# A change to a kernel

A Trainium2 kernel in Tile. Each change is traced through the code before it is run; then its result is given, and at the end why.

## The inputs

From the reference program:

~~~python
kernel_name = 'mk_adj_preln_d2_adj_512_d2737d'
def setup_inputs(seed: int = 0):
    np.random.seed(seed)
    _w = jnp.asarray
    def _rec_inputs():
        import jax
        import jax.numpy as jnp
        _gk = jax.random.key(seed)
        x = 7.22e-05 + 1 * jax.random.normal(jax.random.fold_in(_gk, 1), (64, 256, 512), jnp.float32)
        _a = jax.random.bernoulli(jax.random.fold_in(_gk, 2), 0.03125, (256, 256))
        _af = _a.astype(jnp.float32)
        adj = _af
        return x, adj
    x, adj = _rec_inputs()
    def _L0_gnn_setup():
        import jax, jax.numpy as jnp
        import numpy as np
        B, N, D = (8, 2048, 512)
        key = jax.random.key(seed)
        k1, k2, k3, k4, k5 = jax.random.split(key, 5)
        neuron_states = jax.random.normal(k1, (B, N, D), dtype=jnp.float32)
        adjacency = jax.random.randint(k2, (N, N), 0, 2).astype(jnp.float32)
        scale = 1.0 / np.sqrt(D)
        Wq = jax.random.normal(k3, (D, D), dtype=jnp.float32) * scale
        Wk = jax.random.normal(k4, (D, D), dtype=jnp.float32) * scale
        Wv = jax.random.normal(k5, (D, D), dtype=jnp.float32) * scale
        return {'neuron_states': neuron_states, 'adjacency': adjacency, 'Wq': Wq, 'Wk': Wk, 'Wv': Wv}
    _L0_gnn_all = _L0_gnn_setup()
    _L0_gnn_in = {k: v for k, v in _L0_gnn_all.items() if k in ('Wq', 'Wk', 'Wv', )}
    del _L0_gnn_all
    def _L1_gnn_setup():
        import jax, jax.numpy as jnp
        import numpy as np
        B, N, D, O = (8, 4096, 512, 512)
        key = jax.random.key(seed)
        k1, k2, k3, k4 = jax.random.split(key, 4)
        x = jax.random.normal(k1, (B, N, D), dtype=jnp.float32)
        adj = jax.random.uniform(k2, (N, N), dtype=jnp.float32)
        weight = jax.random.normal(k3, (D, O), dtype=jnp.float32) * 0.02
        bias = jax.random.normal(k4, (O,), dtype=jnp.float32) * 0.02
        return {'x': x, 'adj': adj, 'weight': weight, 'bias': bias}
    _L1_gnn_all = _L1_gnn_setup()
    _L1_gnn_in = {k: v for k, v in _L1_gnn_all.items() if k in ('weight', 'bias', )}
    del _L1_gnn_all
    return {
        "x": x,
        "adj": adj,
        "L0_gnn_Wq": _L0_gnn_in["Wq"],
        "L0_gnn_Wk": _L0_gnn_in["Wk"],
        "L0_gnn_Wv": _L0_gnn_in["Wv"],
        "L1_gnn_weight": _L1_gnn_in["weight"],
        "L1_gnn_bias": _L1_gnn_in["bias"],
    }
~~~

## The kernel

This version passes the check below.

~~~python
from contextlib import ExitStack
import concourse.bass as bass
import concourse.tile as tile
from concourse import mybir
from concourse.bass import ts
from concourse.masks import make_identity
from concourse._compat import with_exitstack
F32 = mybir.dt.float32
F32R = mybir.dt.float32r
I32 = mybir.dt.int32
AF = mybir.ActivationFunctionType
ALU = mybir.AluOpType
EngineType = mybir.EngineType
EPS = 1e-5
@with_exitstack
def kernel_body(
    ctx: ExitStack,
    tc: tile.TileContext,
    x: bass.AP,
    adj: bass.AP,
    wq: bass.AP,
    wk: bass.AP,
    wv: bass.AP,
    weight: bass.AP,
    bias: bass.AP,
    out: bass.AP,
):
    nc = tc.nc
    P = 128
    B, N, D = x.shape
    DC = D // P
    NC = N // P
    NB = 2
    TC = NB * NC
    T = NB * N
    NP = B // NB
    HD = D // 2
    HT_ = T // 2
    HC = DC // 2
    S = 32
    xs = x.rearrange("(i b) (c p) d -> i p b c d", b=NB, p=P)
    outs = out.rearrange("(i b) (c p) d -> i p b c d", b=NB, p=P)
    const = ctx.enter_context(tc.tile_pool(name="const", bufs=1))
    twice = ctx.enter_context(tc.tile_pool(name="twice", bufs=2))
    work = ctx.enter_context(tc.tile_pool(name="work", bufs=1))
    whole = ctx.enter_context(tc.tile_pool(name="whole", bufs=2))
    small = ctx.enter_context(tc.tile_pool(name="small", bufs=3))
    ps_m = ctx.enter_context(tc.tile_pool(name="ps_m", bufs=8, space=bass.MemoryType.PSUM))
    X, H, HL, G, GS, V, R, H2, Y = ({} for _ in range(9))
    ring = [const.tile([P, NB, NC, D], F32, name=f"x_ring{n}") for n in range(5)]
    blocks = const.tile([P, TC, DC, P], F32, name="blocks")
    def load(i):
        X[i] = ring[i % len(ring)]
        nc.sync.dma_start(out=X[i], in_=xs[i])
    wq_sb = work.tile([P, DC, D], F32, tag="g", name="wq_sb")
    wk_sb = work.tile([P, DC, D], F32, tag="v", name="wk_sb")
    wv_sb = work.tile([P, DC, D], F32, tag="yt", name="wv_sb")
    adj_sb = const.tile([P, NC, N], F32, name="adj_sb")
    w_sb = const.tile([P, DC, D], F32, name="w_sb")
    bias_bc = const.tile([P, D], F32, name="bias_bc")
    nc.gpsimd.dma_start(out=adj_sb, in_=adj.rearrange("(c p) n -> p c n", p=P))
    for e in range(DC):
        nc.sync.dma_start(out=wq_sb[:, e], in_=wq[e * P : (e + 1) * P, :])
        nc.scalar.dma_start(out=wk_sb[:, e], in_=wk[e * P : (e + 1) * P, :])
    ident = const.tile([P, P], F32, name="ident")
    make_identity(nc, ident)
    ones = const.tile([P, 1], F32, name="ones")
    nc.gpsimd.memset(ones, 1.0)
    warm = const.tile([P, P], F32, name="warm")
    nc.gpsimd.memset(warm, 0.0)
    load(0)
    nc.sync.dma_start(out=wv_sb, in_=wv.rearrange("(c p) d -> p c d", p=P))
    load(1)
    load(2)
    nc.sync.dma_start(out=w_sb, in_=weight.rearrange("(c p) d -> p c d", p=P))
    load(3)
    load(4)
    nc.gpsimd.dma_start(
        out=bias_bc, in_=bass.AP(tensor=bias.tensor, offset=bias.offset, ap=[[0, P], [1, D]])
    )
    def flat(t):
        return t.rearrange("p b c d -> p (b c) d")
    def right_blocks(w):
        return lambda j, k: w[:, j * HC : (j + 1) * HC, k * HD : (k + 1) * HD]
    def right_operands(b, t):
        sub = nc.vector.tensor_sub
        steps = [
            lambda: sub(t[1], b(1, 1), b(0, 1)),
            lambda: sub(b(0, 1), b(0, 1), b(0, 0)),
            lambda: sub(t[0], b(1, 1), b(0, 1)),
            lambda: sub(t[2], b(1, 0), t[0]),
        ]
        return {1: b(0, 0), 2: b(1, 0), 3: b(1, 1), 4: t[2], 5: b(0, 1), 6: t[0], 7: t[1]}, steps
    def weight_operands(w, name):
        t = const.tile([P, 3, HC, HD], F32, name=f"{name}_t")
        return right_operands(right_blocks(w), [t[:, n] for n in range(3)])
    def run(steps):
        for step in steps:
            step()
    def left_blocks(at):
        return lambda i, j: at[:, j * HC : (j + 1) * HC, i]
    def left_operands(pool, at, tag, i):
        s = pool.tile([P, 3, HC, HT_], F32, tag=tag, name=f"{tag}_{i}")
        a = left_blocks(at)
        v = nc.vector
        steps = [
            lambda: v.tensor_sub(s[:, 0], a(0, 0), a(1, 0)),
            lambda: v.tensor_add(a(1, 0), a(1, 0), a(1, 1)),
            lambda: v.tensor_sub(s[:, 1], a(1, 0), a(0, 0)),
            lambda: v.tensor_sub(s[:, 2], a(0, 1), s[:, 1]),
        ]
        return (
            {1: a(0, 0), 2: a(0, 1), 3: s[:, 2], 4: a(1, 1), 5: a(1, 0), 6: s[:, 1], 7: s[:, 0]},
            steps,
        )
    def winograd(product, take, side={}, early=False):
        bank_a = ps_m.tile([P, 512], F32, tag="pm", name="bank_a")
        bank_c = ps_m.tile([P, 512], F32, tag="pm", name="bank_c")
        bank_b = ps_m.tile([P, 512], F32, tag="pm", name="bank_b")
        order = [
            (bank_a, 1, True, 0, 0, True),
            (bank_c, 5, True, 1, 1, True),
            (bank_a, 6, False, 0, 1, True),
            (bank_c, 3, False, 0, 1, False),
            (bank_a, 7, False, 1, 1, False),
            (bank_b, 2, True, 0, 0, False),
            (bank_a, 4, False, 1, 0, True),
        ]
        if early:
            order.insert(1, order.pop(5))
        for at, (bank, n, start, i, k, first) in enumerate(order):
            product(bank, n, start)
            take(i, k, bank, first)
            for work_item in side.get(at, ()):
                work_item()
    def product_tokens_moving(left, right):
        def product(bank, n, start):
            for e in range(HC):
                for d in range(HC):
                    nc.tensor.matmul(
                        bank[:, e * HT_ : (e + 1) * HT_], right[n][:, d, ts(e, P)], left[n][:, d, :],
                        start=(start and e == 0 and d == 0), stop=(d == HC - 1),
                        skip_group_check=True,
                    )
        return product
    def product_weights_moving(left, right):
        def product(bank, n, start):
            for b in range(NB):
                for d in range(HC):
                    nc.tensor.matmul(
                        bank[:, b * HD : (b + 1) * HD], left[n][:, d, ts(b, P)], right[n][:, d, :],
                        start=(start and b == 0 and d == 0), stop=(d == HC - 1),
                        skip_group_check=True,
                    )
        return product
    def product_of_tokens(left, right):
        def product(bank, n, start):
            for b in range(NB):
                for d in range(HC):
                    nc.tensor.matmul(
                        bank[:, ts(b, P)], right[n][:, d, ts(b, P)], left[n][:, d, ts(b, P)],
                        start=(start and b == 0 and d == 0), stop=(d == HC - 1),
                        skip_group_check=True,
                    )
        return product
    def norm(src):
        st = small.tile([P, TC, 6], F32, tag="st", name="st")
        mv = small.tile([P, TC, 2], F32, tag="mv", name="mv")
        rs = small.tile([P, TC], F32, tag="rs", name="rs")
        nb = small.tile([P, TC], F32, tag="nb", name="nb")
        def chunk(c):
            nc.vector.bn_stats(st[:, c, :], src[:, c, :])
            nc.vector.bn_aggr(mv[:, c, :], st[:, c, :])
        def root():
            nc.vector.tensor_scalar(rs, mv[:, :, 1], 0.0, EPS, op0=ALU.max, op1=ALU.add)
            nc.scalar.activation(rs, rs, AF.Sqrt)
        def end():
            nc.vector.reciprocal(rs, rs)
            nc.vector.scalar_tensor_tensor(nb, mv[:, :, 0], -1.0, rs, op0=ALU.mult, op1=ALU.mult)
        def relu(dst, c):
            nc.scalar.activation(
                dst, src[:, c, :], AF.Relu, bias=nb[:, c : c + 1], scale=rs[:, c : c + 1]
            )
        return [(lambda c=c: chunk(c)) for c in range(TC)], root, end, relu
    def ln0(i):
        if i == 0:
            H[i] = blocks.rearrange("p c d e -> p c (d e)")
        else:
            H[i] = work.tile([P, TC, D], F32, tag="h", name=f"h_{i}")
        h = H[i]
        chunks, root, end, relu = norm(flat(X[i]))
        return chunks, root, end, [(lambda c=c: relu(h[:, c, :], c)) for c in range(TC)]
    def new_ht(i):
        return twice.tile([P, DC, NC, NB * P], F32, tag="ht", name=f"ht_{i}")
    def transposes_by_matmul(i):
        h, ht = H.pop(i), new_ht(i)
        for d in range(DC):
            pt = ps_m.tile([P, T], F32, tag="pm", name="pt")
            for half in range(NC):
                for b in range(NB):
                    nc.tensor.transpose(
                        pt[:, ts(half * NB + b, P)], h[:, b * NC + half, ts(d, P)], ident
                    )
            nc.scalar.copy(ht[:, d].rearrange("p h t -> p (h t)"), pt)
        HL[i], sums = left_operands(twice, ht, "hs", i)
        return sums
    def place_blocks(i):
        h = H.pop(i)
        hv = h.rearrange("p c (d e) -> p c d e", e=P)
        for j in range(P // S):
            for k in range(P // S):
                nc.sync.dma_start(
                    out=blocks[ts(j, S), :, :, ts(k, S)], in_=hv[ts(k, S), :, :, ts(j, S)]
                )
    def transpose_blocks(i):
        ht = new_ht(i)
        by_half = blocks.rearrange("p (b h) d n -> p b h d n", b=NB)
        def step(d, half):
            nc.vector.transpose(
                ht[:, d, half].rearrange("p (b n) -> p b n", b=NB), by_half[:, :, half, d]
            )
        HL[i], sums = left_operands(twice, ht, "hs", i)
        return [(lambda d=d, k=k: step(d, k)) for d in range(DC) for k in range(NC)], sums
    def project_g(i, side={}):
        g = work.tile([P, DC, NC, HT_], F32, tag="g", name=f"g_{i}")
        def take(t, k, bank, first):
            dst = g[:, k * HC : (k + 1) * HC, t, :]
            src = bank.rearrange("p (e t) -> p e t", e=HC)
            if first:
                nc.scalar.copy(dst, src)
            else:
                nc.vector.tensor_add(dst, src, dst)
        winograd(product_tokens_moving(HL[i], m_right), take, side)
        t = work.tile([P, 3, HC, HT_], F32, tag="gt", name=f"gt_{i}")
        G[i], GS[i] = right_operands(
            lambda j, k: g[:, j * HC : (j + 1) * HC, k], [t[:, n] for n in range(3)]
        )
    def project_v(i, side={}, tag="v"):
        V[i] = work.tile([P, NB, NC, D], F32, tag=tag, name=f"v_{i}")
        def take(t, k, bank, first):
            dst = V[i][:, :, t, k * HD : (k + 1) * HD]
            src = bank.rearrange("p (b e) -> p b e", b=NB)
            if first:
                nc.scalar.copy(dst, src)
            else:
                nc.vector.tensor_add(dst, src, dst)
        winograd(product_weights_moving(HL[i], wv_right), take, side)
    def scores(i, side={}):
        left, right = HL.pop(i), G.pop(i)
        rel = work.tile([P, NB, NC, N], F32, tag="rel", name=f"rel_{i}")
        placed = work.tile([P, NB, NC, NC, P], F32, tag="placed", name=f"placed_{i}")
        turned = work.tile([P, NB, NC, NC, P], F32, tag="turned", name=f"turned_{i}")
        square = work.tile([P, N], F32, tag="square", name=f"square_{i}")
        rn = small.tile([P, NB, NC], F32, tag="rn", name="rn")
        R[i] = turned
        def take(t, k, bank, first):
            dst = rel[:, :, k, ts(t, P)]
            src = bank[:, :HT_].rearrange("p (b m) -> p b m", b=NB)
            if first:
                nc.scalar.copy(dst, src)
            else:
                nc.vector.tensor_add(dst, src, dst)
        def mask(k):
            nc.vector.tensor_mul(
                rel[:, :, k], rel[:, :, k], adjt_sb[:, k : k + 1, :].to_broadcast([P, NB, N])
            )
        def square_sum(b, k):
            nc.scalar.activation(square, rel[:, b, k], AF.Square, accum_out=rn[:, b, k : k + 1])
        def root():
            nc.scalar.activation(rn, rn, AF.Sqrt)
        def inverse():
            nc.vector.reciprocal(rn, rn)
        def scale(b, k):
            nc.scalar.activation(rel[:, b, k], rel[:, b, k], AF.Copy, scale=rn[:, b, k : k + 1])
        def place():
            rv = rel.rearrange("p b k (t m) -> p (b k t) m", m=P)
            pv = placed.rearrange("p b k t n -> p (b k t) n")
            for j in range(P // S):
                for k in range(P // S):
                    nc.sync.dma_start(out=pv[ts(j, S), :, ts(k, S)], in_=rv[ts(k, S), :, ts(j, S)])
        def turn(b, k):
            nc.vector.transpose(turned[:, b, :, k], placed[:, b, k])
        def each(f):
            return [(lambda b=b, k=k: f(b, k)) for k in range(NC) for b in range(NB)]
        winograd(product_of_tokens(left, right), take, side)
        return (
            [lambda: mask(0), lambda: mask(1)], each(square_sum), root, inverse, each(scale), place,
            each(turn),
        )
    def attend(i, side={}):
        rel, v, xt = R.pop(i), flat(V.pop(i)), flat(X[i])
        for b in range(NB):
            for n in range(NC):
                c = b * NC + n
                pm = ps_m.tile([P, 512], F32, tag="pm", name="pu")
                for m in range(NC):
                    nc.tensor.matmul(
                        pm[:, :D], rel[:, b, m, n], v[:, b * NC + m, :],
                        start=(m == 0), stop=(m == NC - 1),
                    )
                nc.vector.tensor_add(xt[:, c, :], pm[:, :D], xt[:, c, :])
                run(side.get(c, ()))
    def ln1(i, exact):
        xt = flat(X[i])
        chunks, root, end, relu = norm(xt)
        H2[i] = work.tile([P, 2, TC, D], F32R if exact else F32, tag="h2", name=f"h2_{i}")
        dst, whole_h = H2[i], {}
        if not exact:
            H2[i] = dst[:, 0]
        def relu_bias(c):
            if exact:
                whole_h[c] = whole.tile([P, D], F32, tag="h2c", name="h2c")
            relu(whole_h[c] if exact else dst[:, 0, c, :], c)
            nc.gpsimd.tensor_tensor(xt[:, c, :], xt[:, c, :], bias_bc, ALU.add)
        def upper(c):
            if exact:
                nc.scalar.copy(dst[:, 0, c, :], whole_h[c])
        def lower(c):
            if exact:
                nc.vector.tensor_sub(dst[:, 1, c, :], whole_h[c], dst[:, 0, c, :].bitcast(F32))
        def each(f):
            return [(lambda c=c: f(c)) for c in range(TC)]
        return chunks, root, end, each(relu_bias), each(upper), each(lower)
    def gather(i, exact, side={}):
        h2 = H2.pop(i)
        if exact:
            terms = [(h2[:, s], adjt_r[:, m, :], m) for m in range(NC) for s in range(2)]
        else:
            terms = [(h2, adjt_sb[:, m, :], m) for m in range(NC)]
        y = work.tile([P, DC, NC, NB, P], F32, tag="yt", name=f"yt_{i}")
        for b in range(NB):
            for d0 in range(0, DC, 2):
                pm = ps_m.tile([P, 2, N], F32, tag="pm", name="py")
                for d in range(2):
                    for n, (left, right, m) in enumerate(terms):
                        nc.tensor.matmul(
                            pm[:, d, :], left[:, b * NC + m, ts(d0 + d, P)], right,
                            start=(n == 0), stop=(n == len(terms) - 1),
                        )
                nc.scalar.copy(
                    y[:, d0 : d0 + 2, :, b, :], pm.rearrange("p d (h n) -> p d h n", h=NC)
                )
                run(side.get(b * 2 + d0 // 2, ()))
        Y[i], steps = left_operands(work, y.rearrange("p d h b n -> p d h (b n)"), "ys", i)
        return steps
    def mix(i, side={}, early=False):
        xt = X.pop(i)
        last, taken = i + 1 == NP, set()
        def take(t, k, bank, first):
            block = (slice(None), slice(None), t, slice(k * HD, (k + 1) * HD))
            nc.vector.tensor_add(xt[block], bank.rearrange("p (b e) -> p b e", b=NB), xt[block])
            if last and ((t, k) in taken or (t, k) == (1, 0)):
                nc.sync.dma_start(out=outs[i][block], in_=xt[block])
            taken.add((t, k))
        winograd(product_weights_moving(Y.pop(i), w_right), take, side, early)
        if not last:
            nc.gpsimd.dma_start(out=outs[i], in_=xt)
    def by_slot(*works):
        side = {}
        for work_items in works:
            for n, items in work_items.items():
                side[n] = side.get(n, []) + list(items)
        return side
    def layer_1(parts):
        root, end, relus, uppers, lowers = parts
        return {
            0: [root, end, relus[0], relus[1]],
            1: [uppers[0], uppers[1], lowers[0]],
            2: [relus[2], lowers[1]],
            3: [relus[3], uppers[2], uppers[3]],
            4: [lowers[2]],
            5: [lowers[3]],
        }
    def before_pairs():
        pz = ps_m.tile([P, 512], F32, tag="pm", name="pz")
        for _ in range(14):
            nc.tensor.matmul(pz[:, :P], warm, warm, start=True, stop=True)
        m_left, left_steps = left_operands(
            work, wq_sb.rearrange("p c (h n) -> p c h n", h=NC), "ys", "m"
        )
        wk_t = work.tile([P, 3, HC, HD], F32, tag="gt", name="wk_t")
        m_factors, right_steps = right_operands(right_blocks(wk_sb), [wk_t[:, n] for n in range(3)])
        low = work.tile([P, NC * N], I32, tag="h", name="low")
        stats, root, end, relus = ln0(0)
        def look():
            nc.vector.tensor_single_scalar(
                low, adj_sb.rearrange("p c n -> p (c n)").bitcast(I32), 0xFFF, op=ALU.bitwise_and
            )
            nc.vector.tensor_reduce(low_max, low, axis=mybir.AxisListType.X, op=ALU.max)
            pf = ps_m.tile([P, 512], F32, tag="pm", name="pf")
            nc.tensor.matmul(pf[0:1, 0:1], low_max, ones, start=True, stop=True)
            nc.vector.tensor_copy(low_any, pf[0:1, 0:1])
        def transpose_adj():
            pt = ps_m.tile([P, 512], F32, tag="pm", name="pta")
            for m in range(NC):
                for n in range(NC):
                    nc.tensor.transpose(
                        pt[:, m * N + n * P : m * N + (n + 1) * P], adj_sb[:, n, ts(m, P)], ident
                    )
            nc.scalar.copy(adjt_sb, pt[:, : NC * N].rearrange("p (m n) -> p m n", m=NC))
        def transpose_wv():
            for d in range(DC):
                pt = ps_m.tile([P, 512], F32, tag="pm", name="ptw")
                for e in range(DC):
                    nc.tensor.transpose(pt[:, ts(e, P)], wv_sb[:, e, ts(d, P)], ident)
                nc.scalar.copy(wvt_sb[:, d, :], pt[:, :D])
        def take(t, k, bank, first):
            dst = m_sb[:, t * HC : (t + 1) * HC, k * HD : (k + 1) * HD]
            src = bank.rearrange("p (c e) -> p c e", c=HC)
            if first:
                nc.scalar.copy(dst, src)
            else:
                nc.vector.tensor_add(dst, src, dst)
        run(left_steps[0:2] + right_steps[0:2])
        winograd(product_weights_moving(m_left, m_factors), take, {
            0: [],
            1: [left_steps[2], right_steps[2]],
            2: [left_steps[3], right_steps[3], look, transpose_adj],
            3: stats[0:2],
            4: stats[2:4] + [root],
            5: [end] + relus + m_steps[0:3] + [transpose_wv],
            6: m_steps[3:4],
        }, early=True)
    adjt_sb = const.tile([P, NC, N], F32, name="adjt_sb")
    adjt_r = const.tile([P, NC, N], F32R, name="adjt_r")
    low_max = const.tile([P, 1], F32, name="low_max")
    low_any = const.tile([1, 1], I32, name="low_any")
    m_sb = const.tile([P, DC, D], F32, name="m_sb")
    wvt_sb = const.tile([P, DC, D], F32, name="wvt_sb")
    m_right, m_steps = weight_operands(m_sb, "m")
    wv_right, wv_steps = weight_operands(wvt_sb, "wv")
    w_right, w_steps = weight_operands(w_sb, "w")
    in_order = {EngineType.PE, EngineType.DVE, EngineType.Activation}
    with tc.manual_schedule(engines=in_order):
        before_pairs()
    inexact = nc.values_load(low_any[0:1, 0:1], min_val=0, max_val=P * 0xFFF)
    assert NP > 5
    def pairs(exact):
        with tc.manual_schedule(engines=in_order):
            first_pairs(exact)
            for i in range(1, NP - 3):
                load_next(i)
                steady(i, exact)
            last_pairs(exact)
    def load_next(i):
        if i + 4 < NP:
            load(i + 4)
    def first_pairs(exact):
        sums = transposes_by_matmul(0)
        stats, root, end, relus = ln0(1)
        run(sums)
        project_g(0, {
            0: stats[0:1], 1: stats[1:2], 2: stats[2:4] + [root], 3: [end] + relus,
            4: wv_steps[0:2], 5: wv_steps[2:3], 6: wv_steps[3:4],
        })
        place_blocks(1)
        turned1, sums1 = transpose_blocks(1)
        gs = GS.pop(0)
        stats, root, end, relus = ln0(2)
        project_v(0, {
            0: gs[0:2], 1: gs[2:3] + stats[0:1], 2: gs[3:4] + stats[1:2], 3: stats[2:3],
            4: stats[3:4] + [root], 5: [end], 6: turned1[0:2],
        }, tag="yt")
        masks, squares, norm_root, inverse, scales, place, turns = scores(0, {
            0: turned1[2:4], 1: turned1[4:6], 2: turned1[6:8], 3: relus[0:1] + sums1[0:1],
            4: relus[1:2] + sums1[1:2], 5: relus[2:3], 6: relus[3:4],
        })
        place_blocks(2)
        stats, root, end, relus = ln0(3)
        project_g(1, {
            0: sums1[2:4] + masks[0:1], 1: masks[1:2] + squares[0:2] + stats[0:1],
            2: squares[2:4] + stats[1:2], 3: [norm_root] + stats[2:3],
            4: [inverse] + scales + [place] + stats[3:4] + [root], 5: [end] + w_steps[0:1],
            6: w_steps[1:4],
        })
        gs = GS.pop(1)
        turned2, sums2 = transpose_blocks(2)
        project_v(1, {
            0: gs[0:2], 1: gs[2:3] + turned2[0:2], 2: gs[3:4] + turned2[2:4], 3: turned2[4:6],
            4: turned2[6:8], 5: turns[0:2] + relus[0:2], 6: turns[2:4] + relus[2:4],
        })
        place_blocks(3)
        masks, squares, norm_root, inverse, scales, place, turns = scores(1, {
            0: sums2[0:1], 1: sums2[1:2], 2: sums2[2:3], 6: sums2[3:4],
        })
        stats, *parts = ln1(0, exact)
        attend(0, {c: [stats[c]] for c in range(TC)})
        turned3, sums3 = transpose_blocks(3)
        project_g(2, by_slot(layer_1(parts), {
            0: masks[0:1], 1: masks[1:2], 2: squares, 3: [norm_root], 4: [inverse] + scales + [place],
            5: turned3[0:2], 6: turned3[2:6],
        }))
        if exact:
            nc.vector.tensor_copy(adjt_r, adjt_sb)
        y_steps = gather(0, exact, {0: turned3[6:8], 1: sums3[0:2], 2: sums3[2:3], 3: sums3[3:4]})
        stats, root, end, relus = ln0(4)
        mix(0, {
            0: y_steps[0:2], 1: y_steps[2:4], 2: stats[0:1], 3: stats[1:2], 4: stats[2:3],
            5: stats[3:4] + [root] + turns[0:2], 6: [end] + turns[2:4] + relus,
        }, early=True)
        place_blocks(4)
    def steady(i, exact):
        stats, root, end, relus, uppers, lowers = ln1(i, exact)
        gs = GS.pop(i + 1)
        attend(i, {c: [stats[c]] for c in range(TC)})
        project_v(i + 1, {
            0: [root, gs[0], end, relus[0], relus[1]],
            1: [uppers[0], uppers[1], gs[1], lowers[0]],
            2: [relus[2], lowers[1]],
            3: [relus[3], uppers[2], uppers[3], gs[2]],
            4: [lowers[2]],
            5: [lowers[3], gs[3]],
        })
        masks, squares, norm_root, inverse, scales, place, turns = scores(i + 1)
        turned, sums = transpose_blocks(i + 3)
        y_steps = gather(i, exact, {
            0: masks + turned[0:1],
            1: squares[0:2] + turned[1:3],
            2: squares[2:4] + turned[3:5],
            3: [norm_root, inverse] + turned[5:8],
        })
        project_g(i + 2, {
            0: scales + [place] + y_steps[0:1],
            1: y_steps[1:3],
            2: y_steps[3:4] + sums[0:1],
            3: sums[1:2],
            4: sums[2:3],
            5: sums[3:4],
        })
        if i + 4 < NP:
            stats, root, end, relus = ln0(i + 4)
            mix(i, {n: [stats[n]] for n in range(TC)} | {4: [root], 5: [end] + turns + relus})
            place_blocks(i + 4)
        else:
            mix(i, {5: turns})
    def last_pairs(exact):
        a, b, c = NP - 3, NP - 2, NP - 1
        stats, *parts = ln1(a, exact)
        gs = GS.pop(b)
        attend(a, {n: [stats[n]] for n in range(TC)})
        project_v(b, by_slot({0: gs[0:1], 1: gs[1:2], 3: gs[2:3], 5: gs[3:4]}, layer_1(parts)))
        masks, squares, norm_root, inverse, scales, place, turns = scores(b)
        y_steps = gather(a, exact, {
            0: masks, 1: squares[0:2], 2: squares[2:4], 3: [norm_root, inverse],
        })
        project_g(c, {0: scales + [place] + y_steps[0:1], 1: y_steps[1:3], 2: y_steps[3:4]})
        gs = GS.pop(c)
        project_v(c, {
            0: gs[0:1], 1: gs[1:2], 2: gs[2:3], 3: gs[3:4], 5: turns[0:2], 6: turns[2:4],
        }, tag="h")
        masks, squares, norm_root, inverse, scales, place, turns = scores(c)
        stats, *parts = ln1(b, exact)
        attend(b, by_slot({n: [stats[n]] for n in range(TC)}, {
            1: masks[0:1], 2: masks[1:2] + squares[0:2], 3: squares[2:4],
        }))
        mix(a, by_slot({0: [norm_root, inverse]}, layer_1(parts), {1: scales + [place]}))
        y_steps = gather(b, exact, {2: turns[0:2], 3: turns[2:4]})
        stats, *parts = ln1(c, exact)
        attend(c, {n: [stats[n], y_steps[n]] for n in range(TC)})
        mix(b, layer_1(parts))
        y_steps = gather(c, exact)
        mix(c, {0: y_steps[0:2], 1: y_steps[2:4]}, early=True)
    first = dict(X), H[0]
    with tc.If(inexact < 1) as either:
        pairs(True)
    X.update(first[0])
    H[0] = first[1]
    with either.Else():
        pairs(False)
_INS = ["x", "adj", "L0_gnn_Wq", "L0_gnn_Wk", "L0_gnn_Wv", "L1_gnn_weight", "L1_gnn_bias"]
_OUTS = [((64, 256, 512), "float32")]
def kernel(**inputs):
    import numpy as _np
    import concourse.bacc as _bacc
    import concourse.tile as _tile
    from concourse import mybir as _mybir
    from concourse.bass_utils import run_bass_kernel_spmd as _run
    nc = _bacc.Bacc("TRN2", target_bir_lowering=False, num_devices=1)
    arrays, args = {}, []
    for name in _INS:
        a = _np.ascontiguousarray(inputs[name])
        arrays[f"in_{name}_dram"] = a
        args.append(nc.dram_tensor(f"in_{name}_dram", a.shape, _mybir.dt.from_np(a.dtype), kind="ExternalInput").ap())
    for i, (shape, dtype) in enumerate(_OUTS):
        dt = _mybir.dt.from_np(_np.dtype(dtype))
        args.append(nc.dram_tensor(f"out_{i}_dram", shape, dt, kind="ExternalOutput").ap())
    with _tile.TileContext(nc) as tc:
        kernel_body(tc, *args)
    r = _run(nc, [arrays], core_ids=[0])
    got = tuple(r.results[0][f"out_{i}_dram"] for i in range(len(_OUTS)))
    return got[0]
~~~

## The check

Each version is built for the chip and then run in the instruction-level simulator with its race detector on. The run must end, and the outputs must be finite and agree with the reference within bounds. A version can fail by a data race, a semaphore race, a deadlock, NaN or inf, wrong values, a read of memory that it has not written, or a refusal by the build. The simulator fills memory that was never written with NaN and refuses most reads of bytes that still belong to an earlier tile. Tile gives a tile its slot at its first write; tiles of one tag take their slots in the order in which the code first writes them, while other ready work may be reordered; a deadlock over slots is found when the kernel is built.

## Change 1, to the kernel above

~~~diff
--- before.py
+++ after.py
@@ -49,48 +49,47 @@
     X, H, HL, G, GS, V, R, H2, Y = ({} for _ in range(9))
     ring = [const.tile([P, NB, NC, D], F32, name=f"x_ring{n}") for n in range(5)]
     blocks = const.tile([P, TC, DC, P], F32, name="blocks")
-    def load(i):
+    def load(i, queue=nc.sync):
         X[i] = ring[i % len(ring)]
-        nc.sync.dma_start(out=X[i], in_=xs[i])
+        queue.dma_start(out=X[i], in_=xs[i])
     wq_sb = work.tile([P, DC, D], F32, tag="g", name="wq_sb")
     wk_sb = work.tile([P, DC, D], F32, tag="v", name="wk_sb")
     wv_sb = work.tile([P, DC, D], F32, tag="yt", name="wv_sb")
     adj_sb = const.tile([P, NC, N], F32, name="adj_sb")
     w_sb = const.tile([P, DC, D], F32, name="w_sb")
     bias_bc = const.tile([P, D], F32, name="bias_bc")
-    nc.gpsimd.dma_start(out=adj_sb, in_=adj.rearrange("(c p) n -> p c n", p=P))
+    nc.scalar.dma_start(out=adj_sb, in_=adj.rearrange("(c p) n -> p c n", p=P))
     for e in range(DC):
         nc.sync.dma_start(out=wq_sb[:, e], in_=wq[e * P : (e + 1) * P, :])
         nc.scalar.dma_start(out=wk_sb[:, e], in_=wk[e * P : (e + 1) * P, :])
-    ident = const.tile([P, P], F32, name="ident")
-    make_identity(nc, ident)
+    load(0)
     ones = const.tile([P, 1], F32, name="ones")
     nc.gpsimd.memset(ones, 1.0)
     warm = const.tile([P, P], F32, name="warm")
     nc.gpsimd.memset(warm, 0.0)
-    load(0)
-    nc.sync.dma_start(out=wv_sb, in_=wv.rearrange("(c p) d -> p c d", p=P))
-    load(1)
-    load(2)
-    nc.sync.dma_start(out=w_sb, in_=weight.rearrange("(c p) d -> p c d", p=P))
-    load(3)
-    load(4)
-    nc.gpsimd.dma_start(
-        out=bias_bc, in_=bass.AP(tensor=bias.tensor, offset=bias.offset, ap=[[0, P], [1, D]])
-    )
+    ident = const.tile([P, P], F32, name="ident")
+    make_identity(nc, ident)
+    def load_wv():
+        nc.scalar.dma_start(out=wv_sb, in_=wv.rearrange("(c p) d -> p c d", p=P))
+    def load_w_and_bias():
+        nc.scalar.dma_start(out=w_sb, in_=weight.rearrange("(c p) d -> p c d", p=P))
+        nc.scalar.dma_start(
+            out=bias_bc, in_=bass.AP(tensor=bias.tensor, offset=bias.offset, ap=[[0, P], [1, D]])
+        )
     def flat(t):
         return t.rearrange("p b c d -> p (b c) d")
     def right_blocks(w):
         return lambda j, k: w[:, j * HC : (j + 1) * HC, k * HD : (k + 1) * HD]
     def right_operands(b, t):
         sub = nc.vector.tensor_sub
+        diff = t[3] if len(t) > 3 else b(0, 1)
         steps = [
             lambda: sub(t[1], b(1, 1), b(0, 1)),
-            lambda: sub(b(0, 1), b(0, 1), b(0, 0)),
-            lambda: sub(t[0], b(1, 1), b(0, 1)),
+            lambda: sub(diff, b(0, 1), b(0, 0)),
+            lambda: sub(t[0], b(1, 1), diff),
             lambda: sub(t[2], b(1, 0), t[0]),
         ]
-        return {1: b(0, 0), 2: b(1, 0), 3: b(1, 1), 4: t[2], 5: b(0, 1), 6: t[0], 7: t[1]}, steps
+        return {1: b(0, 0), 2: b(1, 0), 3: b(1, 1), 4: t[2], 5: diff, 6: t[0], 7: t[1]}, steps
     def weight_operands(w, name):
         t = const.tile([P, 3, HC, HD], F32, name=f"{name}_t")
         return right_operands(right_blocks(w), [t[:, n] for n in range(3)])
@@ -245,7 +244,7 @@
             else:
                 nc.vector.tensor_add(dst, src, dst)
         winograd(product_weights_moving(HL[i], wv_right), take, side)
-    def scores(i, side={}):
+    def scores(i, side={}, by_matmul=False):
         left, right = HL.pop(i), G.pop(i)
         rel = work.tile([P, NB, NC, N], F32, tag="rel", name=f"rel_{i}")
         placed = work.tile([P, NB, NC, NC, P], F32, tag="placed", name=f"placed_{i}")
@@ -282,7 +281,19 @@
             nc.vector.transpose(turned[:, b, :, k], placed[:, b, k])
         def each(f):
             return [(lambda b=b, k=k: f(b, k)) for k in range(NC) for b in range(NB)]
+        def turn_at_once():
+            for b in range(NB):
+                pt = ps_m.tile([P, T], F32, tag="pm", name="pr")
+                for t in range(NC):
+                    for k in range(NC):
+                        nc.tensor.transpose(
+                            pt[:, ts(t * NC + k, P)], rel[:, b, k, ts(t, P)], ident
+                        )
+                nc.scalar.copy(turned[:, b].rearrange("p t k n -> p (t k n)"), pt)
         winograd(product_of_tokens(left, right), take, side)
+        if by_matmul:
+            masks = [lambda: mask(0), lambda: mask(1)]
+            return masks, each(square_sum), root, inverse, each(scale), turn_at_once
         return (
             [lambda: mask(0), lambda: mask(1)], each(square_sum), root, inverse, each(scale), place,
             each(turn),
@@ -372,15 +383,17 @@
             5: [lowers[3]],
         }
     def before_pairs():
+        root_table = small.tile([P, 1], F32, tag="rt", name="root_table")
+        nc.scalar.activation(root_table, ones, AF.Sqrt)
         pz = ps_m.tile([P, 512], F32, tag="pm", name="pz")
-        for _ in range(14):
+        for _ in range(8):
             nc.tensor.matmul(pz[:, :P], warm, warm, start=True, stop=True)
         m_left, left_steps = left_operands(
             work, wq_sb.rearrange("p c (h n) -> p c h n", h=NC), "ys", "m"
         )
-        wk_t = work.tile([P, 3, HC, HD], F32, tag="gt", name="wk_t")
-        m_factors, right_steps = right_operands(right_blocks(wk_sb), [wk_t[:, n] for n in range(3)])
-        low = work.tile([P, NC * N], I32, tag="h", name="low")
+        wk_t = work.tile([P, 4, HC, HD], F32, tag="h", name="wk_t")
+        m_factors, right_steps = right_operands(right_blocks(wk_sb), [wk_t[:, n] for n in range(4)])
+        low = work.tile([P, NC * N], I32, tag="rel", name="low")
         stats, root, end, relus = ln0(0)
         def look():
             nc.vector.tensor_single_scalar(
@@ -403,7 +416,10 @@
                 pt = ps_m.tile([P, 512], F32, tag="pm", name="ptw")
                 for e in range(DC):
                     nc.tensor.transpose(pt[:, ts(e, P)], wv_sb[:, e, ts(d, P)], ident)
-                nc.scalar.copy(wvt_sb[:, d, :], pt[:, :D])
+                if d < HC:
+                    nc.scalar.copy(wvt_sb[:, d, :], pt[:, :D])
+                else:
+                    nc.vector.tensor_copy(wvt_sb[:, d, :], pt[:, :D])
         def take(t, k, bank, first):
             dst = m_sb[:, t * HC : (t + 1) * HC, k * HD : (k + 1) * HD]
             src = bank.rearrange("p (c e) -> p c e", c=HC)
@@ -411,14 +427,16 @@
                 nc.scalar.copy(dst, src)
             else:
                 nc.vector.tensor_add(dst, src, dst)
-        run(left_steps[0:2] + right_steps[0:2])
+        look()
+        transpose_adj()
+        run([right_steps[1], left_steps[0], left_steps[1]])
         winograd(product_weights_moving(m_left, m_factors), take, {
-            0: [],
+            0: [load_wv],
             1: [left_steps[2], right_steps[2]],
-            2: [left_steps[3], right_steps[3], look, transpose_adj],
-            3: stats[0:2],
-            4: stats[2:4] + [root],
-            5: [end] + relus + m_steps[0:3] + [transpose_wv],
+            2: stats[0:2] + [lambda: load(1, nc.scalar)],
+            3: stats[2:4] + [root, right_steps[0], lambda: load(2, nc.scalar)],
+            4: [transpose_wv, end] + relus + [left_steps[3], right_steps[3]],
+            5: m_steps[0:3],
             6: m_steps[3:4],
         }, early=True)
     adjt_sb = const.tile([P, NC, N], F32, name="adjt_sb")
@@ -450,7 +468,9 @@
         stats, root, end, relus = ln0(1)
         run(sums)
         project_g(0, {
-            0: stats[0:1], 1: stats[1:2], 2: stats[2:4] + [root], 3: [end] + relus,
+            0: stats[0:1] + [lambda: load(3, nc.scalar)],
+            1: stats[1:2] + [lambda: load(4, nc.scalar)],
+            2: stats[2:4] + [root, load_w_and_bias], 3: [end] + relus,
             4: wv_steps[0:2], 5: wv_steps[2:3], 6: wv_steps[3:4],
         })
         place_blocks(1)
@@ -476,28 +496,30 @@
         gs = GS.pop(1)
         turned2, sums2 = transpose_blocks(2)
         project_v(1, {
-            0: gs[0:2], 1: gs[2:3] + turned2[0:2], 2: gs[3:4] + turned2[2:4], 3: turned2[4:6],
-            4: turned2[6:8], 5: turns[0:2] + relus[0:2], 6: turns[2:4] + relus[2:4],
+            0: gs[0:2], 1: gs[2:3] + turned2[0:2], 2: gs[3:4] + turned2[2:4] + relus[0:2],
+            3: turned2[4:6] + relus[2:4], 4: turned2[6:8], 5: turns[0:2], 6: turns[2:4],
         })
         place_blocks(3)
         masks, squares, norm_root, inverse, scales, place, turns = scores(1, {
             0: sums2[0:1], 1: sums2[1:2], 2: sums2[2:3], 6: sums2[3:4],
         })
         stats, *parts = ln1(0, exact)
-        attend(0, {c: [stats[c]] for c in range(TC)})
+        attend(0, by_slot({c: [stats[c]] for c in range(TC)}, {
+            0: masks[0:1], 1: masks[1:2] + squares[0:2], 2: squares[2:4] + [norm_root],
+        }))
         turned3, sums3 = transpose_blocks(3)
-        project_g(2, by_slot(layer_1(parts), {
-            0: masks[0:1], 1: masks[1:2], 2: squares, 3: [norm_root], 4: [inverse] + scales + [place],
-            5: turned3[0:2], 6: turned3[2:6],
-        }))
         if exact:
             nc.vector.tensor_copy(adjt_r, adjt_sb)
-        y_steps = gather(0, exact, {0: turned3[6:8], 1: sums3[0:2], 2: sums3[2:3], 3: sums3[3:4]})
+        project_g(2, by_slot(layer_1(parts), {
+            1: [inverse], 3: scales + [place], 4: turned3[0:1], 5: turned3[1:2], 6: turned3[2:4],
+        }))
+        y_steps = gather(0, exact, {0: turned3[4:6], 1: turned3[6:7], 2: turned3[7:8]})
+        run(y_steps[0:2])
         stats, root, end, relus = ln0(4)
         mix(0, {
-            0: y_steps[0:2], 1: y_steps[2:4], 2: stats[0:1], 3: stats[1:2], 4: stats[2:3],
-            5: stats[3:4] + [root] + turns[0:2], 6: [end] + turns[2:4] + relus,
-        }, early=True)
+            0: y_steps[2:3], 1: y_steps[3:4] + stats[0:1], 2: stats[1:2], 3: stats[2:3],
+            4: stats[3:4] + [root], 5: [end] + turns + relus, 6: sums3,
+        })
         place_blocks(4)
     def steady(i, exact):
         stats, root, end, relus, uppers, lowers = ln1(i, exact)
@@ -548,18 +570,20 @@
         project_v(c, {
             0: gs[0:1], 1: gs[1:2], 2: gs[2:3], 3: gs[3:4], 5: turns[0:2], 6: turns[2:4],
         }, tag="h")
-        masks, squares, norm_root, inverse, scales, place, turns = scores(c)
+        masks, squares, norm_root, inverse, scales, turn_at_once = scores(c, by_matmul=True)
         stats, *parts = ln1(b, exact)
         attend(b, by_slot({n: [stats[n]] for n in range(TC)}, {
             1: masks[0:1], 2: masks[1:2] + squares[0:2], 3: squares[2:4],
         }))
-        mix(a, by_slot({0: [norm_root, inverse]}, layer_1(parts), {1: scales + [place]}))
-        y_steps = gather(b, exact, {2: turns[0:2], 3: turns[2:4]})
+        mix(a, by_slot({0: [norm_root, inverse]}, layer_1(parts), {1: scales}))
+        turn_at_once()
+        y_steps = gather(b, exact)
         stats, *parts = ln1(c, exact)
         attend(c, {n: [stats[n], y_steps[n]] for n in range(TC)})
         mix(b, layer_1(parts))
         y_steps = gather(c, exact)
-        mix(c, {0: y_steps[0:2], 1: y_steps[2:4]}, early=True)
+        run(y_steps[0:2])
+        mix(c, {0: y_steps[2:4]})
     first = dict(X), H[0]
     with tc.If(inexact < 1) as either:
         pairs(True)
~~~

### Trace

1. The diff, hunk by hunk.
- `load` gains a `queue` argument. adj moves from the gpsimd queue to the scalar queue. `load(0)` moves earlier, and `ident` is built after `warm`. The wv, w and bias loads become closures on the scalar queue, with `load(1)` to `load(4)` called later.
- `right_operands` accepts a fourth temporary, `diff`.
- `scores` gains `by_matmul` and `turn_at_once`, which uses one "pm" bank per b and writes `turned`.
- `before_pairs` adds `root_table` (tag "rt") and cuts the warm matmuls to 8. `wk_t` grows to `[P, 4, HC, HD]` in tag "h", and `low` goes to tag "rel". Half of the `ptw` copies go to Vector. `look`, `transpose_adj` and the winograd side work are rescheduled.
- `first_pairs` adds loads 3 and 4 and w/bias to `project_g(0)`, and moves `relus`, `masks`, `squares`, `turned3`, `sums3` and the y steps.
- `last_pairs` uses the PE turn for pair c, and `y_steps` run partly before the last mix.

2. Space. HC=2, HD=256, HT_=256, T=512.
- const is about 5·8192 + 8192 + 2048 + 8192 + 2048 + 512 + 512 + 2048 + 2048 + 8192 + 8192 + 3·6144 = 101376 bytes.
- twice is 2·8192 + 2·6144 = 28672.
- work is g, v, yt and h at 8192 each, ys and gt at 6144 each, rel, placed and turned at 4096 each, square 1024 and h2 16384, which gives 74752.
- whole is 4096. The sum is 208896.
- The tiny tiles add under 3 KiB even at 128 bytes each, "rt" included. The Trainium skill's SBUF page gives about 208 KiB usable, which is 212992, so it fits.
- The new `wk_t` is 4·2·256·4 = 8192 bytes, equal to `h`. `low` is 2048, within rel's 4096.

3. Does the new home of `wk_t` collide with `h_1`? Both use tag "h" with one buffer. `wk_t` is first written and last read inside `before_pairs`, and `h_1` is first written by relus in slot 3 of `project_g(0)`. H[0] uses `blocks`, not "h". The tag order is consistent and closes no cycle. `low` is consumed by `tensor_reduce` before `rel_0` is written.

4. Are loads on the scalar queue written before they are read?
- `load_wv` is called in slot 0, and `transpose_wv` reads `wv_sb` in slot 4.
- `load(1)` is in slot 2 of `before_pairs`, and `ln0(1)` comes in `first_pairs`.
- `load(2)` is in slot 3, ahead of `ln0(2)`.
- `load(3)` and `load(4)` are in `project_g(0)`, ahead of `ln0(3)` and `ln0(4)`.
- `load_w_and_bias` runs in slot 2 of the same product. `w_steps` start in `project_g(1)`, and `bias_bc` is read by `ln1(0)` later.
- Both branches call `first_pairs`, so each branch loads them. These close.

5. The winograd order in `before_pairs` uses `early=True`. The printed list by index is a1, c5, a6, c3, a7, b2, a4. `order.insert(1, order.pop(5))` gives index 0: product 1; 1: product 2; 2: product 5; 3: product 6; 4: product 3; 5: product 7; 6: product 4. Per index the code runs `product(bank, n, start)`, then `take(...)`, then `for work_item in side.get(at, ())`. A side item of slot s therefore comes after the product of slot s.

6. The right operands for that order.
- `diff = t[3]` is written by `right_steps[1]` before the winograd. Product 5 at index 2 reads it.
- `t[0]` comes from `right_steps[2]` in slot 1, and product 6 at index 3 reads it.
- `t[1]` comes from `right_steps[0]` in slot 3, and product 7 at index 5 reads it. Since `b(0, 1)` is no longer overwritten, `b11 - b01` is still right that late.
- `t[2]` comes from `right_steps[3]` in slot 4, and product 4 at index 6 reads it.
- All the right operands are in time.

7. The left operands. The map is `{1: a(0, 0), 2: a(0, 1), 3: s[:, 2], 4: a(1, 1), 5: a(1, 0), 6: s[:, 1], 7: s[:, 0]}`.
- `s[:, 0]` and the updated `a(1, 0)` come from `left_steps[0]` and `left_steps[1]` before the winograd.
- `s[:, 1]` comes from `left_steps[2]` in slot 1, before product 6 at index 3.
- `s[:, 2]` comes from `left_steps[3]`, now in `4: [transpose_wv, end] + relus + [left_steps[3], right_steps[3]]`. Product 3 is itself index 4.

Is the write ahead of the read? By step 5 it is not. The matmuls of product 3 use `left[3][:, d, ts(b, P)]` and are emitted before slot 4's side items. The earlier version had `left_steps[3]` in slot 2, two products ahead.

8. Could other content be in `s[:, 2]`, or could the scheduler swap the pair?
- `s` is the first tile of tag "ys" in `work`, whose slot no earlier tile used. Only `left_steps[3]` writes its third part.
- The section runs under `manual_schedule` with PE and DVE in order. Tile records the later `tensor_sub` as a write after a read, so it must wait for product 3, which enforces the wrong order. It is ordered, so it is no race.
- The read covers d=0 and 1 and b=0 and 1, hence all of `s[:, 2]`, 2048 bytes per partition, never written. The simulator holds NaN there, and product 3 reads it.

9. The remaining places, briefly.
- `mix(0)` now has the ordinary order a1, c5, a6, c3. `y_steps[0:2]` run before it, step 2 in slot 0 precedes product 6 at index 2, and step 3 in slot 1 precedes product 3 at index 3.
- `mix(c)` does the same with both in slot 0.
- `sums3` in slot 6 of `mix(0)` precedes `project_g(3)` in `steady(1)`.
- `turn_at_once` reads `rel` after `scales` in slot 1 of `mix(a)` and writes `turned` before `attend(c)`. The four 128-column transposes fill one 2 KiB bank, and nothing accumulates, which the Trainium skill's PSUM page accepts.
- `attend(b)` has read the old `turned` by then.

10. Weighing. The queue moves, tags, space and PE turn close. The one fault is certain on every schedule and stands at the very start: product 3 of the wq/wk product reads `s[:, 2]` before its only write. The forecast is a read of never-written memory. The same event could be reported as NaN, since that is what those bytes hold, but the cause is the unwritten read.

Verdict before the run: it reads memory that it has not written, or goes out of bounds (chance of passing: 3 in 100).

### Result

The version read memory that it had not written, or went out of bounds.

~~~text
RuntimeError: Attempt to read data for sbuf tensor ys_m_126 (id: 31) accessed memory that's uninitialized
~~~

## Trying a fix

Step 7 already found this fault, and step 8 the unwritten bytes: `ys_m_126` in the message is the tile `s` of `left_operands` for "m", whose third part product 3 reads before `left_steps[3]`. A repair must emit that step after `left_steps[2]` and before index 4; slot 2 restores the earlier place.

~~~diff
--- before.py
+++ after.py
@@ -434,7 +434,7 @@
             0: [load_wv],
             1: [left_steps[2], right_steps[2]],
-            2: stats[0:2] + [lambda: load(1, nc.scalar)],
+            2: [left_steps[3]] + stats[0:2] + [lambda: load(1, nc.scalar)],
             3: stats[2:4] + [root, right_steps[0], lambda: load(2, nc.scalar)],
-            4: [transpose_wv, end] + relus + [left_steps[3], right_steps[3]],
+            4: [transpose_wv, end] + relus + [right_steps[3]],
             5: m_steps[0:3],
             6: m_steps[3:4],
~~~

`left_steps[3]` now follows `left_steps[2]` of slot 1 and precedes product 3 at index 4, so all of `s[:, 2]` is written before it is read. `right_steps[3]` in slot 4 still precedes product 4 at index 6. No tile or byte is added. What remains is a fault that the early stop hid, in the moved loads, the rearranged side work or the PE turn; the recount of those orders finds none. Chance of passing: 88 in 100.

The patched version passed the check.

The run confirms that with `left_steps[3]` in slot 2 the read finds written bytes; it was simulated, not run on a chip. The patch cures the fault: it moves the only write ahead of the read and adds no wait beyond that dependency. It gives up only the move of this step to slot 4. No other printed place needs mending, but no run tested the queue moves, tag changes or PE turn alone.

## Why change 1 failed

The rule that decides is that a side item of slot s is emitted after the product of index s, so a side item that writes an operand needs a smaller slot than its reader's index. It comes from the loop in `winograd`. Before the change `left_steps[3]` stood in slot 2, ahead of index 4. A chip would be harmed too (not run): product 3 would multiply stale SBUF bytes into `m_sb`, which every pair uses.

The trace in hindsight. Steps 5 and 7 decided it, and both hold: the product-before-side rule and the slot of `left_steps[3]`. Step 8 rightly added that Tile fixes this order, so no race arises.

The result settles step 10's doubt between an unwritten read and NaN: the checker stopped at the read. The patched version keeps the queue moves, the tag changes and the PE turn, so as a whole they pass in the simulator.

To carry over. When side work is moved between slots of the winograd loop, list the product order with `early` applied and check that each operand's writing step runs before the loop or lies in a slot before, not equal to, the index of the product that reads it.
